# Router logits in the attention phase: packed high and low weight halves in one product, then a matmul against a folding matrix in place of the transposes

A Trainium2 kernel in raw Bass, reviewed for correctness before it was run.

## The reference

~~~python
import numpy as np
import jax
import jax.numpy as jnp
def _softmax(x, axis=-1):
    return jax.nn.softmax(x, axis=axis)
def _gelu(x):
    return jax.nn.gelu(x, approximate=True)
def _silu(x):
    return jax.nn.silu(x)
def _sigmoid(x):
    return jax.nn.sigmoid(x)
def _layernorm(x, axis=-1, eps=1e-05):
    m = jnp.mean(x, axis=axis, keepdims=True)
    v = jnp.var(x, axis=axis, keepdims=True)
    return (x - m) / jnp.sqrt(v + eps)
def _scatter_add(tgt, idx, src, axis=0):
    return tgt.at[idx].add(src)
def _segment_sum(src, seg, n):
    return jax.ops.segment_sum(src, seg, n)
kernel_name = 'mk_seq_postln_d1_jaxref_r4_80aa3b'
def setup_inputs(seed: int=0):
    np.random.seed(seed)
    _w = jnp.asarray
    def _L0_attn_setup():
        import jax, jax.numpy as jnp
        import numpy as np
        GROUP = 64
        MAX_REL = 32
        def _silu(x):
            return x * jax.nn.sigmoid(x)
        def _ln(x, w, b, eps=1e-05):
            m = x.mean(-1, keepdims=True)
            v = ((x - m) ** 2).mean(-1, keepdims=True)
            return (x - m) / jnp.sqrt(v + eps) * w + b
        def _rope(x):
            n, d = (x.shape[-2], x.shape[-1])
            half = d // 2
            pos = jnp.arange(n, dtype=x.dtype)
            inv_freq = 10000.0 ** (-jnp.arange(half, dtype=x.dtype) / half)
            sinusoid = pos[:, None] * inv_freq[None, :]
            sin, cos = (jnp.sin(sinusoid), jnp.cos(sinusoid))
            x1, x2 = (x[..., :half], x[..., half:])
            return jnp.concatenate([x1 * cos - x2 * sin, x2 * cos + x1 * sin], axis=-1)
        key = jax.random.key(seed)
        ks = jax.random.split(key, 8)
        B, N, D, QK, H = (4, 1024, 256, 64, 512)
        s = 0.02
        return {'x': jax.random.normal(ks[0], (B, N, D), dtype=jnp.float32), 'ln1_w': jnp.ones((D,), jnp.float32), 'ln1_b': jnp.zeros((D,), jnp.float32), 'Wqk': jax.random.normal(ks[1], (QK, D), jnp.float32) * s, 'bqk': jnp.zeros((QK,), jnp.float32), 'Wv': jax.random.normal(ks[2], (H, D), jnp.float32) * s, 'bv': jnp.zeros((H,), jnp.float32), 'Wg': jax.random.normal(ks[3], (H, D), jnp.float32) * s, 'bg': jnp.zeros((H,), jnp.float32), 'Wo': jax.random.normal(ks[4], (D, H), jnp.float32) * s, 'bo': jnp.zeros((D,), jnp.float32), 'ln2_w': jnp.ones((D,), jnp.float32), 'ln2_b': jnp.zeros((D,), jnp.float32), 'gamma': jax.random.normal(ks[5], (4, QK), jnp.float32) * 0.02, 'beta': jnp.zeros((4, QK), jnp.float32), 'pos_emb': jax.random.normal(ks[6], (2 * MAX_REL + 1,), jnp.float32)}
    _L0_attn_in = _L0_attn_setup()
    def _L0_ffn_setup():
        import jax, jax.numpy as jnp
        import numpy as np
        import math
        N_EMBD = 256
        HIDDEN = 4 * N_EMBD
        N_EXPERTS = 8
        TOP_K = 2
        B, T = (4, 512)
        def new_gelu(x):
            c = math.sqrt(2.0 / math.pi)
            return 0.5 * x * (1.0 + jnp.tanh(c * (x + 0.044715 * x * x * x)))
        def _moe_forward(x, Wfc_s, bfc_s, Wproj_s, bproj_s, Wr, Wfc, bfc, Wproj, bproj):
            Bb, Tt, C = x.shape
            xf = x.reshape(Bb * Tt, C)
            N = Bb * Tt
            shared = new_gelu(xf @ Wfc_s + bfc_s) @ Wproj_s + bproj_s
            logits = xf @ Wr
            probs = jax.nn.softmax(logits, axis=-1)
            topk_p, topk_i = jax.lax.top_k(probs, TOP_K)
            topk_p = topk_p / jnp.sum(topk_p, axis=-1, keepdims=True)
            gate = jnp.zeros((N, N_EXPERTS), dtype=xf.dtype)
            gate = gate.at[jnp.arange(N)[:, None], topk_i].add(topk_p)
            routed = jnp.zeros_like(xf)
            for e in range(N_EXPERTS):
                h = new_gelu(xf @ Wfc[e] + bfc[e]) @ Wproj[e] + bproj[e]
                routed = routed + h * gate[:, e:e + 1]
            return (shared + routed).reshape(Bb, Tt, C)
        key = jax.random.key(seed)
        ks = jax.random.split(key, 10)
        s = 0.02
        return {'x': jax.random.normal(ks[0], (B, T, N_EMBD), dtype=jnp.float32), 'Wfc_s': jax.random.normal(ks[1], (N_EMBD, HIDDEN), dtype=jnp.float32) * s, 'bfc_s': jnp.zeros((HIDDEN,), dtype=jnp.float32), 'Wproj_s': jax.random.normal(ks[2], (HIDDEN, N_EMBD), dtype=jnp.float32) * s, 'bproj_s': jnp.zeros((N_EMBD,), dtype=jnp.float32), 'Wr': jax.random.normal(ks[3], (N_EMBD, N_EXPERTS), dtype=jnp.float32) * s, 'Wfc': jax.random.normal(ks[4], (N_EXPERTS, N_EMBD, HIDDEN), dtype=jnp.float32) * s, 'bfc': jnp.zeros((N_EXPERTS, HIDDEN), dtype=jnp.float32), 'Wproj': jax.random.normal(ks[5], (N_EXPERTS, HIDDEN, N_EMBD), dtype=jnp.float32) * s, 'bproj': jnp.zeros((N_EXPERTS, N_EMBD), dtype=jnp.float32)}
    _L0_ffn_in = _L0_ffn_setup()
    _d = {'L0_attn_x': _L0_attn_in['x'], 'L0_attn_ln1_w': _L0_attn_in['ln1_w'], 'L0_attn_ln1_b': _L0_attn_in['ln1_b'], 'L0_attn_Wqk': _L0_attn_in['Wqk'], 'L0_attn_bqk': _L0_attn_in['bqk'], 'L0_attn_Wv': _L0_attn_in['Wv'], 'L0_attn_bv': _L0_attn_in['bv'], 'L0_attn_Wg': _L0_attn_in['Wg'], 'L0_attn_bg': _L0_attn_in['bg'], 'L0_attn_Wo': _L0_attn_in['Wo'], 'L0_attn_bo': _L0_attn_in['bo'], 'L0_attn_ln2_w': _L0_attn_in['ln2_w'], 'L0_attn_ln2_b': _L0_attn_in['ln2_b'], 'L0_attn_gamma': _L0_attn_in['gamma'], 'L0_attn_beta': _L0_attn_in['beta'], 'L0_attn_pos_emb': _L0_attn_in['pos_emb'], 'L0_ffn_Wfc_s': _L0_ffn_in['Wfc_s'], 'L0_ffn_bfc_s': _L0_ffn_in['bfc_s'], 'L0_ffn_Wproj_s': _L0_ffn_in['Wproj_s'], 'L0_ffn_bproj_s': _L0_ffn_in['bproj_s'], 'L0_ffn_Wr': _L0_ffn_in['Wr'], 'L0_ffn_Wfc': _L0_ffn_in['Wfc'], 'L0_ffn_bfc': _L0_ffn_in['bfc'], 'L0_ffn_Wproj': _L0_ffn_in['Wproj'], 'L0_ffn_bproj': _L0_ffn_in['bproj']}
    _x0 = _d['L0_attn_x']
    _d['L0_attn_x'] = jax.random.normal(jax.random.fold_in(jax.random.key(seed), 1), (8, 512, 256), dtype=_x0.dtype)
    del _x0
    return _d
def reference(L0_attn_x, L0_attn_ln1_w, L0_attn_ln1_b, L0_attn_Wqk, L0_attn_bqk, L0_attn_Wv, L0_attn_bv, L0_attn_Wg, L0_attn_bg, L0_attn_Wo, L0_attn_bo, L0_attn_ln2_w, L0_attn_ln2_b, L0_attn_gamma, L0_attn_beta, L0_attn_pos_emb, L0_ffn_Wfc_s, L0_ffn_bfc_s, L0_ffn_Wproj_s, L0_ffn_bproj_s, L0_ffn_Wr, L0_ffn_Wfc, L0_ffn_bfc, L0_ffn_Wproj, L0_ffn_bproj):
    def _L0_attn_ref(x, ln1_w, ln1_b, Wqk, bqk, Wv, bv, Wg, bg, Wo, bo, ln2_w, ln2_b, gamma, beta, pos_emb):
        import jax, jax.numpy as jnp
        import numpy as np
        GROUP = 64
        MAX_REL = 32
        def _silu(x):
            return x * jax.nn.sigmoid(x)
        def _ln(x, w, b, eps=1e-05):
            m = x.mean(-1, keepdims=True)
            v = ((x - m) ** 2).mean(-1, keepdims=True)
            return (x - m) / jnp.sqrt(v + eps) * w + b
        def _rope(x):
            n, d = (x.shape[-2], x.shape[-1])
            half = d // 2
            pos = jnp.arange(n, dtype=x.dtype)
            inv_freq = 10000.0 ** (-jnp.arange(half, dtype=x.dtype) / half)
            sinusoid = pos[:, None] * inv_freq[None, :]
            sin, cos = (jnp.sin(sinusoid), jnp.cos(sinusoid))
            x1, x2 = (x[..., :half], x[..., half:])
            return jnp.concatenate([x1 * cos - x2 * sin, x2 * cos + x1 * sin], axis=-1)
        b, n, d = x.shape
        G = GROUP
        x = _ln(x, ln1_w, ln1_b)
        qk = _silu(x @ Wqk.T + bqk)
        v = _silu(x @ Wv.T + bv)
        heads = qk[..., None, :] * gamma + beta
        quad_q, lin_q, quad_k, lin_k = (heads[..., i, :] for i in range(4))
        quad_q, lin_q, quad_k, lin_k = map(_rope, (quad_q, lin_q, quad_k, lin_k))
        g = n // G
        rs = lambda t: t.reshape(b, g, G, t.shape[-1])
        qq, lq, qkk, lk, vg = map(rs, (quad_q, lin_q, quad_k, lin_k, v))
        idx = jnp.arange(G)
        dist = jnp.clip(jnp.abs(idx[:, None] - idx[None, :]), 0, MAX_REL)
        bias = pos_emb[dist]
        quad_att = jnp.einsum('bgid,bgjd->bgij', qq, qkk) / G + bias
        attn = jax.nn.relu(quad_att) ** 2
        quad_out = jnp.einsum('bgij,bgje->bgie', attn, vg)
        lin_kv = jnp.einsum('bgnd,bgne->bde', lk, vg) / n
        lin_out = jnp.einsum('bgnd,bde->bgne', lq, lin_kv)
        qo = quad_out.reshape(b, n, -1)
        lo = lin_out.reshape(b, n, -1)
        gate = _silu(x @ Wg.T + bg)
        out = gate * (qo + lo)
        out = out @ Wo.T + bo
        return _ln(out, ln2_w, ln2_b)
    def _L0_ffn_ref(x, Wfc_s, bfc_s, Wproj_s, bproj_s, Wr, Wfc, bfc, Wproj, bproj):
        import jax, jax.numpy as jnp
        import numpy as np
        import math
        N_EMBD = 256
        HIDDEN = 4 * N_EMBD
        N_EXPERTS = 8
        TOP_K = 2
        B, T = (4, 512)
        def new_gelu(x):
            c = math.sqrt(2.0 / math.pi)
            return 0.5 * x * (1.0 + jnp.tanh(c * (x + 0.044715 * x * x * x)))
        def _moe_forward(x, Wfc_s, bfc_s, Wproj_s, bproj_s, Wr, Wfc, bfc, Wproj, bproj):
            Bb, Tt, C = x.shape
            xf = x.reshape(Bb * Tt, C)
            N = Bb * Tt
            shared = new_gelu(xf @ Wfc_s + bfc_s) @ Wproj_s + bproj_s
            logits = xf @ Wr
            probs = jax.nn.softmax(logits, axis=-1)
            topk_p, topk_i = jax.lax.top_k(probs, TOP_K)
            topk_p = topk_p / jnp.sum(topk_p, axis=-1, keepdims=True)
            gate = jnp.zeros((N, N_EXPERTS), dtype=xf.dtype)
            gate = gate.at[jnp.arange(N)[:, None], topk_i].add(topk_p)
            routed = jnp.zeros_like(xf)
            for e in range(N_EXPERTS):
                h = new_gelu(xf @ Wfc[e] + bfc[e]) @ Wproj[e] + bproj[e]
                routed = routed + h * gate[:, e:e + 1]
            return (shared + routed).reshape(Bb, Tt, C)
        return _moe_forward(x, Wfc_s, bfc_s, Wproj_s, bproj_s, Wr, Wfc, bfc, Wproj, bproj)
    x = L0_attn_x
    x = _layernorm(x + _L0_attn_ref(x, L0_attn_ln1_w, L0_attn_ln1_b, L0_attn_Wqk, L0_attn_bqk, L0_attn_Wv, L0_attn_bv, L0_attn_Wg, L0_attn_bg, L0_attn_Wo, L0_attn_bo, L0_attn_ln2_w, L0_attn_ln2_b, L0_attn_gamma, L0_attn_beta, L0_attn_pos_emb), axis=-1)
    x = _layernorm(x + _L0_ffn_ref(x, L0_ffn_Wfc_s, L0_ffn_bfc_s, L0_ffn_Wproj_s, L0_ffn_bproj_s, L0_ffn_Wr, L0_ffn_Wfc, L0_ffn_bfc, L0_ffn_Wproj, L0_ffn_bproj), axis=-1)
    return x
_drawn_inputs = setup_inputs
def setup_inputs(seed=0):
    import zlib
    import numpy as np
    out = dict(_drawn_inputs(seed))
    spreads = {'L0_attn_ln1_w': (1.0, 0.2),
     'L0_attn_ln1_b': (0.0, 0.1),
     'L0_attn_bqk': (0.0, 2.0),
     'L0_attn_bv': (0.0, 0.1),
     'L0_attn_bg': (0.0, 0.1),
     'L0_attn_bo': (0.0, 0.1),
     'L0_attn_ln2_w': (1.0, 0.2),
     'L0_attn_ln2_b': (0.0, 0.1),
     'L0_attn_beta': (0.0, 0.8),
     'L0_ffn_bfc_s': (0.0, 0.1),
     'L0_ffn_bproj_s': (0.0, 0.1),
     'L0_ffn_bfc': (0.0, 0.323),
     'L0_ffn_bproj': (0.0, 0.1)}
    factors = {'L0_attn_Wqk': 8.0, 'L0_attn_gamma': 8.0}
    for name, (base, spread) in spreads.items():
        noise = np.random.default_rng([zlib.crc32(name.encode()), seed]).standard_normal(out[name].shape)
        drawn = base * np.exp(spread * noise) if base else spread * noise
        out[name] = jnp.asarray(drawn.astype(out[name].dtype))
    for name, factor in factors.items():
        out[name] = (out[name] * factor).astype(out[name].dtype)
    return out
~~~

## The kernel before

This version passed the check below.

Parts that the change does not touch are left out, as marked.

~~~python
from contextlib import ExitStack
import numpy as np
import concourse.bass as bass
from concourse import mybir
F32 = mybir.dt.float32
F32R = mybir.dt.float32r
BF16 = mybir.dt.bfloat16
I32 = mybir.dt.int32
U32 = mybir.dt.uint32
ALU = mybir.AluOpType
ACT = mybir.ActivationFunctionType
AX = mybir.AxisListType.X
P = 128
B, T, D = 8, 512, 256
N = B * T
QK = 64
E = 512
G = 64
MAX_REL = 32
HID = 1024
NE = 8
KD = D // P
KE = E // P
KH = HID // P
TT = T // P
NT = N // P
S = 512
ST = S // P
HS = S // 2
HT = HS // P
SHARED = N // S
FIRST = SHARED - 4
UNITS = (2 * N - NE) // HS + NE
BIG = (UNITS - NE) // 2
SMALL = UNITS - 2 * BIG
assert SMALL >= NE
ROUTED = BIG + SMALL
assert ROUTED % 2 == 0
SLOTS = UNITS * HS
COLS = SLOTS // P
ROW = D + 2
EPS = 1e-5
LO = 32
BR = LO + 1
RSQRT_SEED = float(0x5F3759DF)
BQK, GQ, GK, BQ, BK, L1W, L1B, BG = 0, 2, 4, 6, 8, 10, 12, 14
NVEC = 18
# ... lines 48 to 85 left out
def moments(nc, link, st, mean, var, tmp):
    part = lambda i: st[:, :, i]
    nc.vector.tensor_tensor(mean, part(1), part(4), ALU.add)
    nc.vector.tensor_tensor(tmp, part(1), part(4), ALU.subtract)
    link(nc.vector.tensor_tensor(var, part(2), part(5), ALU.add))
    nc.vector.tensor_scalar(mean, mean, 0.5, None, ALU.mult)
# ... lines 92 to 94 left out
def build(nc, a, out):
    ctx = ExitStack()
    def sem(name):
        return ctx.enter_context(nc.semaphore(name))
    XHL = nc.dram_tensor("x1_parts", (B, P, 2 * KD * T), F32, kind="Internal").ap()
    X1D = nc.dram_tensor("x1_rows", (N, ROW), F32, kind="Internal").ap()
    RES = nc.dram_tensor("residual_sums", (N + S, D), F32, kind="Internal").ap()
    with ctx:
        keep = lambda n, s, t: ctx.enter_context(nc.sbuf_tensor("k_" + n, s, t))
        ident = keep("ident", [P, P], F32)
        ones2 = keep("ones2", [P, P], F32R)
        logits = keep("logits", [P, NT, NE], F32)
        wstage = keep("wstage", [P, 2, KD * HID], F32)
        SHW = 1 - FIRST % 2
# ... lines 109 to 117 left out
        bank = [ctx.enter_context(nc.psum_tensor(f"bank{i}", [P, 512], F32)) for i in range(8)]
        attention(nc, a, locals())
        experts(nc, a, out, locals())
def attention(nc, a, shared):
    ident, ones2, logits = (shared[k] for k in ("ident", "ones2", "logits"))
    wstage, wfc1, wpj1, bpj_raw, bpj = (shared[k] for k in ("wstage", "wfc1", "wpj1", "bpj_raw", "bpj"))
    xTh, xTl, uh, ld_xT = (shared[k] for k in ("xTh", "xTl", "uh", "ld_xT"))
    fc_mm, h_ev, hh_rd, hl_rd, pj_mm, bank = (shared[k] for k in ("fc_mm", "h_ev", "hh_rd", "hl_rd", "pj_mm", "bank"))
    bfc, SHW = shared["bfc"], shared["SHW"]
    XHL, X1D, RES = (shared[k] for k in ("XHL", "X1D", "RES"))
    with ExitStack() as ctx:
        sb = lambda n, s, t=F32: ctx.enter_context(nc.sbuf_tensor("s_" + n, s, t))
        sem = lambda n: ctx.enter_context(nc.semaphore(n))
        pair = lambda n, s: [sb(n + p, s, F32R) for p in "hl"]
        vec = sb("vec", [P, NVEC])
        rope = sb("rope", [P, 2, T])
        offs = sb("offs", [P, 2, T])
        bias = sb("bias", [P, G])
        ln2 = sb("ln2", [P, 2, D])
        wr = sb("wr", [P, KD, NE])
        wqk, wv, wg, wo = (pair(n, s) for n, s in (("wqk", [P, KD, P]), ("wv", [P, KD, E]),
                                                   ("wg", [P, KD, E]), ("wo", [P, KE, D])))
        wrh, wrl = pair("wr", [P, KD, NE])
        bv2 = sb("bv2", [P, E], F32R)
        bo2 = sb("bo2", [P, D], F32R)
        ones_raw = sb("ones_raw", [P, P])
        x_in = sb("x_in", [P, TT, D])
        x_res = sb("x_res", [P, TT, D])
        xn = sb("xn", [P, TT, D])
        xT = sb("xT", [P, KD, T])
        v = sb("v", [P, TT, E])
        qk = sb("qk", [P, 2, T])
        qkr = sb("qkr", [P, 2, T])
        heads = sb("heads", [P, 2, T])
        kT = sb("kT", [P, TT, P])
        att = sb("att", [P, TT, P])
        kvh, kvl = pair("kv", [P, E])
        lq = sb("lq", [P, T], F32R)
        u = sb("u", [P, KE, T])
        ul = sb("ul", [P, KE, T], F32R)
        z = sb("z", [P, TT, D])
        lgT = sb("lgT", [P, T])
        x1 = sb("x1", [P, TT, D])
        x1T = sb("x1T", [P, KD, T])
        x1h, x1l = pair("x1", [P, KD, T])
        st = sb("st", [P, 2 * TT, 6])
        mean = sb("mean", [P, 2 * TT])
# ... lines 165 to 173 left out
        raw_bv, raw_bo = raw[0:BR, 3584:3584 + E], shared["bpj_raw"][1 - SHW]
        ld_v0, ld_c0, ld_c1, ld_c = sem("norm_consts_loaded"), sem("bias_rows_loaded"), sem("rope_loaded"), sem("consts_loaded")
        ld_w = [sem(f"{n}_loaded") for n in ("wqk", "wv", "wg", "wo")]
        ld_x, ld_r = sem("x_loaded"), sem("residual_loaded")
        ld_s = sem("shared_weights_loaded")
        filled = sem("spare_rows_filled")
        wh_rd, wl_rd, split_s = sem("weights_hi_ready"), sem("weights_lo_ready"), sem("shared_weights_split")
        dve_own, scale_rd = sem("vector_own"), sem("scales_ready")
        xn_ready, xT_mm, xT_ev, xTh_rd, xTl_rd = (sem(n) for n in ("xn_ready", "xT_transposed", "xT_evacuated", "xTh_ready", "xTl_ready"))
        v_mm, v_ev, q_mm, q_ev, qkr_rd, heads_rd = (sem(n) for n in ("v_product", "v_ready", "qk_product", "qk_ready", "qk_roped", "heads_ready"))
        o_mm, o_ev, g_mm, g_ev = (sem(n) for n in ("o_product", "o_evacuated", "gate_product", "gate_ready"))
        lqh_rd, lql_rd, lq_rd, kvl_rd = (sem(n) for n in ("lin_q_hi_ready", "lin_q_lo_ready", "lin_q_lo_moved", "kv_lo_ready"))
        kT_mm, kT_ev, sc_mm, att_rd, kv_mm, kv_ev = (sem(n) for n in ("kT_transposed", "kT_ready", "scores_product", "att_ready", "kv_product", "kv_ready"))
        u_mm, u_ml, uh_rd, ul_rd = (sem(n) for n in ("u_product", "u_gated", "uh_ready", "ul_ready"))
        res_rd, res_used, x1_rd, x1T_mm, x1T_ev, lt_mm, lt_ev, lg_mm, lg_ev = (sem(n) for n in (
            "residual_ready", "residual_used", "x1_ready", "x1T_transposed", "x1T_evacuated", "logits_product", "logits_evacuated",
            "logits_transposed", "logits_ready"))
        x1h_rd, x1l_rd, sh_st, x1_st = (sem(n) for n in ("x1h_ready", "x1l_ready", "parts_stored", "x1_stored"))
        tab_rd, zeroed = sem("tables_ready"), sem("bias_tiles_zeroed")
        block = ctx.enter_context(nc.Block())
        x_view = a["x"].rearrange("(b t p) d -> b p t d", b=B, p=P)
        x1_view = X1D[:, 0:D].rearrange("(b t p) d -> b p t d", b=B, p=P)
        res_view = RES[0:N, :].rearrange("(b t p) d -> b p t d", b=B, p=P)
        CONSTS = 6
        def stages(b):
            is_main, ahead = (not is_int(b) or b < B), (not is_int(b) or b < B - 1)
            return is_main, ahead, not is_int(b) or 1 <= b <= B, not is_int(b) or 2 <= b <= B + 1
        def steps(engine, step, last_in_loop=B - 1, end=B + 2):
            for b in range(3):
                step(b)
            with engine.Fori(3, last_in_loop) as b:
                step(b)
            for b in range(last_in_loop, end):
                step(b)
        def bidx(ap, b):
            return ap[bass.ds(b, 1)].rearrange("b p t d -> (b p) t d")
        weights, raws = (wqk, wv, wg, wo), (raw_qk, raw_v, raw_g, raw_o)
        @block.sync
        def _(sp):
            sp.dma_start(x_in[:, :, :], bidx(x_view, 0)).then_inc(ld_x, 16)
            def load(done, *pairs):
                for dst, src in pairs:
                    sp.dma_start(dst, src).then_inc(done, 16)
            load(ld_v0, (vec[:, :], a["vec"]), (ident[:, :], a["ident"]))
            load(ld_w[0], (raw_qk, a["wqk"]))
            load(ld_w[1], (raw_v, a["wv"]))
            load(ld_c0, (raw_bv, a["rows"][:, 0, :]), (raw_bo[:, :], a["rows"][:, 1, 0:D]), (ones_raw[:, :], a["ones"]))
            load(ld_c1, (rope[:, :, :], a["rope"]))
            load(ld_w[2], (raw_g, a["wg"]))
            sp.wait_ge(xn_ready, 1)
            sp.dma_start(x_in[:, :, :], bidx(x_view, 1)).then_inc(ld_x, 16)
            load(ld_w[3], (raw_o, a["wo"]))
            load(ld_c, (ln2[:, :, :], a["ln2"]), (wr[:, :, :], a["wr"]),
                 (bfc[SHW][:, :], a["bfc"][NE]), (bpj_raw[SHW][:, :], a["bproj"][NE]))
            skew = a["ext"][G - 1:G - 1 + (2 * G - 2) * G].rearrange("(j n) -> j n", n=2 * G - 2)[:, 0:G]
            for h in range(2):
                sp.dma_start(bias[h * G:(h + 1) * G, :], skew).then_inc(ld_c, 16)
            def first_parts(n):
                done, dst = (((g_mm, 4 * B), (xTh[:, :, :], xTl[:, :, :])), ((o_mm, 2 * B), (uh[:, 0:KD, :], uh[:, KD:, :])))[n]
                sp.wait_ge(*done)
                sp.wait_ge(sh_st, 32 * (B - 2))
                for q in range(2):
                    sp.dma_start(dst[q].bitcast(F32), XHL[n].rearrange("p (q k n) -> q p k n", q=2, k=KD)[q]).then_inc(ld_xT[n], 16)
            def step(b):
                main, ahead, o, last = stages(b)
                if is_int(b) and b >= B:
                    first_parts(b - B)
                if o:
                    need(sp, res_used, b - 1)
                    sp.dma_start(x_res[:, :, :], bidx(x_view, b - 1)).then_inc(ld_r, 16)
                c = b - 2
# ... lines 245 to 255 left out
                if last:
                    dst = XHL[bass.ds(c, 1)].rearrange("b p n -> (b p) n")
                    sp.wait_ge(x1h_rd, 2 * c + 2)
                    sp.dma_start(dst[:, 0:KD * T], x1h[:, :, :].bitcast(F32).rearrange("p k n -> p (k n)")).then_inc(sh_st, 16)
                    sp.wait_ge(x1l_rd, 2 * c + 2)
                    sp.dma_start(dst[:, KD * T:], x1l[:, :, :].bitcast(F32).rearrange("p k n -> p (k n)")).then_inc(sh_st, 16)
                if is_int(b) and b == 0:
                    sp.wait_ge(ld_c, 16 * CONSTS)
                    sp.dma_start(RES[N:, :].rearrange("(p r) d -> p r d", p=P),
                                 ln2[:, 0:1, :].to_broadcast([P, ST, D])).then_inc(filled, 16)
                if is_int(b) and b == 0:
                    sp.wait_ge(wl_rd, 4)
                    sp.dma_start(wstage[:, :, :], a["wall"][NE]).then_inc(ld_s, 16)
            steps(sp, step, B - 2)
            sp.wait_ge(x1_st, 32 * B)
            sp.wait_ge(sh_st, 32 * B)
            sp.wait_ge(filled, 16)
        @block.gpsimd
        def _(pool):
            for tile in (bv2, bo2, *bpj):
                nc.gpsimd.memset(tile[:, :].bitcast(F32), 0.0).then_inc(zeroed, 1)
            nc.gpsimd.memset(lgT[:, :], 0.0)
            nc.gpsimd.memset(att[:, :, :], 0.0).then_inc(tab_rd, 1)
            pool.wait_ge(ld_s, 16)
            for c in range(2):
                w = (wfc1, wpj1)[c]
                src = wstage[:, c, :].rearrange("p (k n) -> p k n", k=w[0].shape[1])
                nc.gpsimd.tensor_scalar(w[0][:, :, :], src, 1.0, 0.0, ALU.mult, ALU.add).then_inc(split_s, 1)
                pool.wait_ge(split_s, 2 * c + 1)
                nc.gpsimd.tensor_tensor(w[1][:, :, :], src, w[0][:, :, :].bitcast(F32), ALU.subtract).then_inc(split_s, 1)
            pool.wait_ge(split_s, 4)
        @block.scalar
        def _(act):
            copy = lambda o, i: nc.scalar.activation(o, i, ACT.Copy)
            def weights_hi(n):
                act.wait_ge(ld_w[n], 16)
                copy(weights[n][0][:], raws[n]).then_inc(wh_rd, 1)
            def x_transposed(b):
                for c in range(KD):
# ... lines 295 to 297 left out
                for c in range(KD):
                    act.wait_ge(xT_ev, 2 * b + c + 1)
                    copy(xTh[:, c, :], xT[:, c, :]).then_inc(xTh_rd, 1)
            def normed(o, i, k, done):
                for t in range(TT):
# ... lines 303 to 305 left out
            def expert_chunk(j):
# ... lines 307 to 310 left out
                need(act, pj_mm, j - 3)
                copy(e_hh[j % 4], e_h[j % 2]).then_inc(hh_rd, 1)
            def beside(*chunks):
                for j in chunks:
                    expert_chunk(j)
            def step(b):
                main, ahead, o, last = stages(b)
                at = lambda n: is_int(b) and b == n
                def keys():
                    act.wait_ge(heads_rd, 2 * b + 2)
                    copy(lq[QK:P, :], heads[QK:P, 0, :]).then_inc(lqh_rd, 1)
                    act.wait_ge(kT_mm, b + 1)
                    copy(kT[:, :, :].rearrange("p t (o n) -> p t o n", o=2),
                         bank[4][:, :].rearrange("p (t o n) -> p t o n", t=TT, o=2)[:, :, 1:2, :].to_broadcast([P, TT, 2, QK])).then_inc(kT_ev, 1)
                if main:
# ... lines 326 to 337 left out
                if not is_int(b) or b >= 3:
                    act.wait_ge(lg_mm, b - 2)
                    copy(logits[:, bass.ds((b - 3) * TT, TT), :], bank[7][:, :].rearrange("p (t n) -> p t n", t=TT)[:, :, 0:NE]).then_inc(lg_ev, 1)
                if last:
                    act.wait_ge(scale_rd, b + 2)
# ... lines 343 to 368 left out
                if last:
                    for k in range(KD):
                        act.wait_ge(x1T_mm, 2 * c + k + 1)
                        need(act, x1l_rd, 2 * (c - 1) + k + 1)
                        copy(x1T[:, k, :], bank[4 + k][:, :]).then_inc(x1T_ev, 1)
                    need(act, sh_st, 32 * c)
                    for k in range(KD):
                        act.wait_ge(x1T_ev, 2 * c + k + 1)
                        copy(x1h[:, k, :], x1T[:, k, :]).then_inc(x1h_rd, 1)
                if main:
                    for m in range(KE):
                        act.wait_ge(u_ml, 4 * b + m + 1)
                        copy(uh[:, m, :], u[:, m, :]).then_inc(uh_rd, 1)
                if at(B):
                    beside(2)
                if at(B + 1):
                    beside(6)
                if last:
                    act.wait_ge(lt_mm, c + 1)
                    copy(lgT[0:NE, :], bank[7][0:NE, :]).then_inc(lt_ev, 1)
                if at(B):
                    beside(3, 4, 5)
            weights_hi(0)
            act.wait_ge(scale_rd, 1)
            normed(xn, x_in, 0, xn_ready)
            act.wait_ge(ld_v0, 32)
            x_transposed(0)
            for n in (1, 2, 3):
                weights_hi(n)
            steps(act, step, end=B + 3)
        @block.vector
        def _(dve):
            link = Links(dve, dve_own)
            tt = nc.vector.tensor_tensor
            stt = nc.vector.scalar_tensor_tensor
            def norm(o, i, k):
                return nc.vector.tensor_scalar(o, i, mean[:, k:k + 1], rs[:, k:k + 1], ALU.subtract, ALU.mult)
            def rstd(lo, hi):
                moments(nc, link, st[:, lo:hi, :], mean[:, lo:hi], var[:, lo:hi], tmp[:, lo:hi])
# ... lines 408 to 416 left out
            def xT_rest(b):
                for c in range(KD):
                    dve.wait_ge(xTh_rd, 2 * b + c + 1)
                    tt(xTl[:, c, :], xT[:, c, :], xTh[:, c, :].bitcast(F32), ALU.subtract).then_inc(xTl_rd, 1)
            def bias_rows(dst, src):
                link(nc.vector.tensor_copy(dst, src))
                tt(dst[LO:BR], src[LO:BR], dst[LO:BR].bitcast(F32), ALU.subtract).then_inc(tab_rd, 1)
            def beside(*chunks):
                for j in chunks:
                    dve.wait_ge(hh_rd, j + 1)
                    tt(e_hl[j % 4], e_h[j % 2], e_hh[j % 4].bitcast(F32), ALU.subtract).then_inc(hl_rd, 1)
            def step(b):
                main, ahead, o, last = stages(b)
# ... lines 430 to 458 left out
                if o:
# ... lines 460 to 466 left out
                    for t in range(TT):
                        stt(z[:, t, :], yo[t], mean[:, TT + t:TT + t + 1], ln2[:, 0, :], ALU.subtract, ALU.mult).then_inc(o_ev, 1)
                    dve.wait_ge(o_ev, 4 * b)
                    dve.wait_ge(res_rd, b)
# ... lines 471 to 473 left out
                if main:
                    dve.wait_ge(lqh_rd, b + 1)
                    tt(qkr[QK:P, 1, :], heads[QK:P, 0, :], lq[QK:P, :].bitcast(F32), ALU.subtract).then_inc(lql_rd, 1)
                    if is_int(b) and b == 0:
                        dve.wait_ge(ld_c, 16 * CONSTS)
                    dve.wait_ge(sc_mm, b + 1)
                    sc = bank[5][:, :].rearrange("p (t n) -> p t n", t=TT)
# ... lines 481 to 489 left out
                    dve.wait_ge(kv_ev, b + 1)
                    stt(kvl[:, :], bank[6][:, :], 1.0 / T, kvh[:, :].bitcast(F32), ALU.mult, ALU.subtract).then_inc(kvl_rd, 1)
                if ahead:
                    xT_rest(b + 1)
                def x1_rest():
                    for k in range(KD):
                        dve.wait_ge(x1h_rd, 2 * c + k + 1)
                        tt(x1l[:, k, :], x1T[:, k, :], x1h[:, k, :].bitcast(F32), ALU.subtract).then_inc(x1l_rd, 1)
                def rest(m):
                    dve.wait_ge(uh_rd, 4 * b + m + 1)
                    tt(ul[:, m, :], u[:, m, :], uh[:, m, :].bitcast(F32), ALU.subtract).then_inc(ul_rd, 1)
                if main:
                    for m in range(KE):
# ... lines 503 to 518 left out
            def weights_lo(n):
                dve.wait_ge(wh_rd, n + 1)
                tt(weights[n][1][:], raws[n], weights[n][0][:].bitcast(F32), ALU.subtract).then_inc(wl_rd, 1)
            weights_lo(0)
            xT_rest(0)
            weights_lo(1)
            dve.wait_ge(ld_c0, 48)
            nc.vector.tensor_copy(ones2[:, :], ones_raw[:, :])
            dve.wait_ge(zeroed, 4)
            bias_rows(bv2[0:BR, :], raw_bv)
            weights_lo(2)
            dve.wait_ge(ld_v0, 32)
            dve.wait_ge(ld_c1, 16)
            for k, c in enumerate((BQ, BK)):
                link(nc.vector.tensor_scalar(offs[:, k, :], rope[:, 0, :], vec[:, c:c + 1], None, ALU.mult))
                link(stt(offs[:, k, :], rope[:, 1, :], vec[:, c + 1:c + 2], offs[:, k, :], ALU.mult, ALU.add))
            step(0)
            weights_lo(3)
            bias_rows(bo2[0:BR, :], raw_bo[:, :])
            dve.wait_ge(ld_c, 16 * CONSTS)
            bias_rows(bpj[SHW][0:BR, :], bpj_raw[SHW][:, :])
            link(nc.vector.tensor_copy(wrh[:, :, :], wr[:, :, :]))
            tt(wrl[:, :, :], wr[:, :, :], wrh[:, :, :].bitcast(F32), ALU.subtract).then_inc(tab_rd, 1)
            step(1)
            step(2)
            with dve.Fori(3, B - 1) as b:
                link.enter(b, 3, STEP_LINKS)
                step(b)
                link.leave()
            link.end(B - 4)
            for b in range(B - 1, B + 2):
                step(b)
        @block.tensor
        def _(pe):
            mm, tr = nc.tensor.matmul, nc.tensor.transpose
            def three(o, wh, wl, xh, xl, start, stop):
                mm(o, wh, xl, start=start, stop=False)
                mm(o, wl, xh, start=False, stop=False)
                return mm(o, wh, xh, start=False, stop=stop)
            def transposes(src, banks, done):
                for c in range(KD):
                    for t in range(TT):
                        last = tr(bank[banks[c]][:, t * P:(t + 1) * P], src[:, t, c * P:(c + 1) * P], ident[:, :])
                    last.then_inc(done, 1)
            def fc(j):
                if j == 0:
                    pe.wait_ge(ld_xT[0], 32)
                    pe.wait_ge(split_s, 4)
                    pe.wait_ge(tab_rd, 5)
                need(pe, h_ev, j - 1)
                rows = slice(j * P, (j + 1) * P)
                for k in range(KD):
                    last_i = three(bank[j % 2][:, :], wfc1[0][:, k, rows], wfc1[1][:, k, rows], xTh[:, k, :], xTl[:, k, :],
                                   k == 0, k == KD - 1)
                last_i.then_inc(fc_mm, 1)
            def proj(j):
                pe.wait_ge(hl_rd, j + 1)
                for t in range(TT):
                    out = bank[2 + t // 2][:, t % 2 * D:t % 2 * D + D]
                    cols = slice(t * P, (t + 1) * P)
                    if j == 0:
                        mm(out, ones2[:, :], bpj[SHW][:, :], start=t % 2 == 0, stop=False, skip_group_check=True)
                    for p, (hs, w) in enumerate(((e_hh, 1), (e_hl, 0), (e_hh, 0))):
                        last_i = mm(out, hs[j % 4][:, cols], wpj1[w][:, j, :], start=False, stop=j == KH - 1 and p == 2,
                                    skip_group_check=True)
                last_i.then_inc(pj_mm, 1)
            def beside(*chunks):
# ... lines 586 to 589 left out
            def step(b):
# ... lines 591 to 595 left out
                if main:
# ... lines 597 to 601 left out
                    for k in range(KD):
                        last_i = three(bank[5][:, :], wqk[0][:, k, :], wqk[1][:, k, :], xTh[:, k, :], xTl[:, k, :], k == 0, k == KD - 1)
                    last_i.then_inc(q_mm, 1)
                    if at(0):
                        pe.wait_ge(wl_rd, 2)
                        pe.wait_ge(tab_rd, 2)
                    for t in range(TT):
                        if t:
                            need(pe, u_ml, 4 * (b - 1) + t)
                        cols = slice(t * P, (t + 1) * P)
                        mm(bank[t][:, :], ones2[:, :], bv2[:, :], start=True, stop=False)
                        for k in range(KD):
                            last_i = three(bank[t][:, :], xTh[:, k, cols], xTl[:, k, cols], wv[0][:, k, :], wv[1][:, k, :],
                                           False, k == KD - 1)
                        last_i.then_inc(v_mm, 1)
                if not is_int(b) or b >= 3:
                    pe.wait_ge(lt_ev, b - 2)
                    for t in range(TT):
                        last_i = tr(bank[7][:, t * P:(t + 1) * P], lgT[:, t * P:(t + 1) * P], ident[:, :])
                    last_i.then_inc(lg_mm, 1)
                if o:
                    if at(1):
                        pe.wait_ge(wl_rd, 4)
                        pe.wait_ge(tab_rd, 3)
                    pe.wait_ge(ul_rd, 4 * b)
                    for t in range(TT):
                        if t == 2:
                            need(pe, lg_ev, c)
                        cols = slice(t * P, (t + 1) * P)
                        out = bank[6 + t // 2][:, t % 2 * D:t % 2 * D + D]
                        mm(out, ones2[:, :], bo2[:, :], start=True, stop=False)
                        for m in range(KE):
                            last_i = three(out, uh[:, m, cols], ul[:, m, cols], wo[0][:, m, :], wo[1][:, m, :], False, m == KE - 1)
                        if t % 2:
                            last_i.then_inc(o_mm, 1)
                def keys_and_scores():
                    need(pe, u_ml, 4 * b)
                    pe.wait_ge(heads_rd, 2 * b + 1)
                    for t in range(TT):
                        last_i = tr(bank[4][:, t * P:(t + 1) * P], heads[:, 1, t * P:(t + 1) * P], ident[:, :])
                    last_i.then_inc(kT_mm, 1)
                    pe.wait_ge(heads_rd, 2 * b + 2)
                    for t in range(TT):
                        cols = slice(t * P, (t + 1) * P)
                        last_i = mm(bank[5][:, cols], heads[0:QK, 1, cols], heads[0:QK, 0, cols], start=True, stop=True)
                    last_i.then_inc(sc_mm, 1)
                def gate():
                    if at(0):
                        pe.wait_ge(wl_rd, 3)
                    for m in range(KE):
                        pe.wait_ge(v_ev, 4 * b + m + 1)
                        rows = slice(m * P, (m + 1) * P)
                        for k in range(KD):
                            last_i = three(bank[m][:, :], wg[0][:, k, rows], wg[1][:, k, rows], xTh[:, k, :], xTl[:, k, :],
                                           k == 0, k == KD - 1)
                        last_i.then_inc(g_mm, 1)
                if main:
# ... lines 659 to 662 left out
                    for t in range(TT):
                        last_i = mm(bank[6][:, :], kT[:, t, :], v[:, t, :], start=t == 0, stop=t == TT - 1)
                    last_i.then_inc(kv_mm, 1)
                if ahead:
# ... lines 667 to 679 left out
                if main:
                    pe.wait_ge(kvl_rd, b + 1)
                    pe.wait_ge(lq_rd, 16 * b + 16)
                    for m in range(KE):
# ... lines 684 to 688 left out
                        out = bank[1 + m]
                        mm(out[:, :], kvh[:, rows], lq[:, :], start=True, stop=False)
                        mm(out[:, :], kvl[:, rows], lq[:, :], start=False, stop=False)
                        for t in range(TT):
                            cols = slice(t * P, (t + 1) * P)
                            last_i = mm(out[:, cols], v[:, t, rows], att[:, t, :], start=False, stop=t == TT - 1)
                        last_i.then_inc(u_mm, 1)
                if at(B):
                    beside(2)
                if at(B + 1):
                    beside(6)
                if last:
                    if at(2):
                        pe.wait_ge(tab_rd, 5)
                    pe.wait_ge(x1l_rd, 2 * c + 2)
                    if ahead:
                        pe.wait_ge(xT_ev, 2 * (b + 1) + 1)
                    if at(B):
                        pe.wait_ge(o_ev, 4 * B)
                    if at(B + 1):
                        pe.wait_ge(lg_ev, c)
                    for k in range(KD):
                        last_i = three(bank[7][0:NE, :], wrh[:, k, :], wrl[:, k, :], x1h[:, k, :], x1l[:, k, :], k == 0, k == KD - 1)
                    last_i.then_inc(lt_mm, 1)
                if at(B):
                    beside(3, 4, 5)
                if at(B + 2):
                    for j in (5, 6, 7):
                        proj(j)
            pe.wait_ge(ld_v0, 32)
            pe.wait_ge(xn_ready, 1)
            transposes(xn, (7, 0), xT_mm)
            steps(pe, step, end=B + 3)
STEP_LINKS, BLOCK_LINKS, SMALL_LINKS = 33, 10, 6
def experts(nc, a, out, shared):
    ident, ones2, logits = (shared[k] for k in ("ident", "ones2", "logits"))
    wstage, wfc1, wpj1, bfc, bpj_raw, bpj = (shared[k] for k in ("wstage", "wfc1", "wpj1", "bfc", "bpj_raw", "bpj"))
    xTh, xTl, uh, ld_xT = (shared[k] for k in ("xTh", "xTl", "uh", "ld_xT"))
    fc_mm, h_ev, hh_rd, hl_rd, pj_mm, bank = (shared[k] for k in ("fc_mm", "h_ev", "hh_rd", "hl_rd", "pj_mm", "bank"))
    XHL, X1D, RES = (shared[k] for k in ("XHL", "X1D", "RES"))
    with ExitStack() as ctx:
        sb = lambda n, s, t=F32: ctx.enter_context(nc.sbuf_tensor("s_" + n, s, t))
        sem = lambda n: ctx.enter_context(nc.semaphore(n))
        SHW = shared["SHW"]
# ... lines 733 to 744 left out
        RING = 4
# ... lines 746 to 777 left out
        ld_tri = sem("masks_loaded")
        ld_c, gates_rd, gates_st = sem("route_consts_loaded"), sem("gates_ready"), sem("gates_stored")
        ld_w = [sem(f"expert_{n}_loaded") for n in ("fc", "pj")]
        ld_b, ld_xb, ld_y = [sem(f"expert_biases_loaded{i}") for i in range(2)], sem("slots_loaded"), [sem(f"results_loaded{i}") for i in range(B)]
# ... lines 782 to 798 left out
        PLAIN = [("fc", j) for j in range(KH)]
        FIRST_T = PLAIN[0:6] + [("T", 0), ("T", 1)] + PLAIN[6:8]
        LATE = range(FIRST + ROUTED, SHARED + ROUTED)
        WITH_T = PLAIN[0:4] + [("T", 0)] + PLAIN[4:6] + [("T", 1)] + PLAIN[6:8]
# ... lines 803 to 812 left out
        PIECES = [("sum", (0, 1)), ("statistics", (0, 1)), ("rstd", (0, 1)), ("sum", (2, 3)), ("statistics", (2, 3)), ("rstd", (2, 3)),
                  ("statistics", (4,)), ("statistics", (5,)), ("rstd", (4, 5)), ("statistics", (6,)), ("rstd", (6,)),
                  ("statistics", (7,)), ("rstd", (7,))]
        AFTER = [(1, 0), (1, 2), (1, 3), (1, 5), (1, 6), (1, 7), (2, 2), (3, 2), (3, 3), (3, 4), (3, 5)]
        SUMS = {(LATE[0] + n, j): piece for (n, j), piece in zip(AFTER, PIECES)}
        NORMS = {(LATE[0] + n, j): b for b, (n, j) in enumerate([(1, 5), (1, 6), (2, 1), (2, 3), (3, 5), (3, 6), (3, 7)])}
        assert len(LATE) == 4 and FIRST == 4
        HOT = 2 * NT // KH
        def order(blocks_fn, engine):
# ... lines 822 to 825 left out
            blocks_fn(FIRST + 1, side(1), WITH_T, 0, r=1, r_next=2)
            for first, rounds, small in ((2, (BIG - 3) // 2, False), (BIG + 1, (SMALL - 3) // 2, True)):
                with engine.Fori(0, rounds) as m:
                    for i in range(2):
# ... lines 830 to 836 left out
        def _(sp):
            def parts(n, i):
                src = XHL[bass.ds(n, 1)].rearrange("b p (q n) -> (b p) q n", q=2)
                for q, dst in enumerate((xh, xl)):
                    sp.dma_start(dst[i][:, :, :].bitcast(F32).rearrange("p k n -> p (k n)"), src[:, q, :]).then_inc(ld_xT[i], 16)
            sp.dma_start(cst[:, :], a["route"]).then_inc(ld_c, 16)
            sp.dma_start(tri[:, :, :], a["tri"]).then_inc(ld_tri, 16)
            for n in range(2, FIRST):
# ... lines 845 to 862 left out
            expert(1, side(1))
            for first, rounds, small in ((2, (BIG - 3) // 2, False), (BIG + 1, (SMALL - 3) // 2, True)):
                with sp.Fori(0, rounds) as m:
                    for i in range(2):
# ... lines 867 to 885 left out
            sp.wait_ge(o_out, 16 * B)
        @block.gpsimd
        def _(pool):
            def gather(r, i):
# ... lines 890 to 912 left out
        def _(act):
# ... lines 914 to 950 left out
            def normed(b):
                act.wait_ge(st_rd, [b in rows_ for kind, rows_ in PIECES if kind == "rstd"].index(True) + 1)
                for t in range(TT):
                    at = b * TT + t
# ... lines 955 to 965 left out
        def _(dve):
# ... lines 967 to 971 left out
            def shifted_logits():
                link(red(cnt[:, 0, :], logits[:, :, :], AX, ALU.max))
                tt(rt[0][:, :, :], logits[:, :, :].rearrange("p t e -> p e t"), per_expert(cnt[:, 0, :]), ALU.subtract).then_inc(d_rd, 1)
            def probabilities():
                dve.wait_ge(e_rd, 1)
# ... lines 977 to 1070 left out
            def split_piece(r, i, piece, small):
# ... lines 1072 to 1080 left out
                else:
                    link(nc.vector.tensor_copy(w[0], src))
                tt(w[1], src, w[0].bitcast(F32), ALU.subtract).then_inc(w_rd[c], 1)
            def slots_meta(r, i, small):
                nt = size(r, small)
# ... lines 1086 to 1096 left out
                link(nc.vector.tensor_copy(bpj[i][0:BR, :], bpj_raw[i][:, :]))
                tt(bpj[i][LO:BR, :], bpj_raw[i][LO:BR, :], bpj[i][LO:BR, :].bitcast(F32), ALU.subtract).then_inc(bpj_rd, 1)
            def masks():
                dve.wait_ge(ld_tri, 16)
# ... lines 1101 to 1144 left out
            def tokens(n, i, plan, bank0, r=None, r_next=None, small=False):
                for k, (kind, j) in enumerate(plan):
                    cols = slice(0, P * (ST if r is None else size(r, small)))
                    if kind == "T":
                        cols = slice(0, size(r_next, small) * P)
                        dve.wait_ge(xh_rd, r_next * 2 + j + 1)
                        tt(xl[1 - i][:, j, cols], fcb[(bank0 + k) % 4][:, cols], xh[1 - i][:, j, cols].bitcast(F32), ALU.subtract).then_inc(xl_rd, 1)
                        continue
                    dve.wait_ge(hh_rd, n * KH + j + 1)
                    tt(hl[j % RING][:, cols], h[j % 2][:, cols], hh[j % RING][:, cols].bitcast(F32), ALU.subtract).then_inc(hl_rd, 1)
                    if is_int(n) and n == 1 and (n, j) in beside:
                        beside[n, j]()
# ... lines 1157 to 1181 left out
            probabilities()
            dve.wait_ge(ld_c, 16)
            order(counted, dve)
            shared_result(LATE[-1], LATE[-1] % 2)
# ... lines 1186 to 1192 left out
        def _(pe):
# ... lines 1194 to 1225 left out
            def tokens(n, i, plan, bank0, r=None, r_next=None, small=False):
                w = buffer(n, i, r)
                before = PLAIN if r is None else FIRST_T if is_int(r) and r == 0 else WITH_T
                for k, (kind, j) in enumerate(plan):
# ... lines 1230 to 1264 left out
                    if is_int(n) and n == 1 and j == 4:
# ... lines 1266 to 1269 left out
                        mm(c[:, 0:NE * NT], trib[:, 0, :], both[:, :], start=True, stop=True)
                        mm(c[:, NE * NT:], trib[:, 1, :], both[:, :], start=True, stop=True).then_inc(cum_mm, 1)
                    if j >= 2:
                        project(n, i, j - 2, r, small)
# ... lines 1274 to 1292 left out
KEY = 0
MOST = N // HS
FULL = KEY + NE
BEFORE = FULL + MOST
BLOCK = BEFORE + NE * NE
TOK = BLOCK + BIG
IOTA = TOK + NT
SPARE = IOTA + P + COLS
ROW_NO = SPARE + COLS
CODE = ROW_NO + 1
GO_ON = CODE + 2 * NT
# ... lines 1304 to 1324 left out
def layout(i):
    f = {k: np.asarray(v) for k, v in i.items()}
    A, F = "L0_attn_", "L0_ffn_"
# ... lines 1328 to 1346 left out
    return {"x": f[A + "x"].reshape(N, D), "vec": vec, "wqk": wqk, "wv": chunks(f[A + "Wv"].T), "wg": chunks(f[A + "Wg"].T),
            "wo": chunks(f[A + "Wo"].T), "rows": rows, "ext": np.tile(ext, G),
            "ln2": np.repeat(np.stack([f[A + "ln2_w"], f[A + "ln2_b"]])[None], P, 0), "wr": chunks(f[F + "Wr"]),
            "wall": wall, "bfc": bfc, "bproj": bproj}
def kernel(**inputs):
# ... lines 1352 to 1355 left out
    aps = {k: nc.dram_tensor(k, v.shape, mybir.dt.from_np(v.dtype), kind="ExternalInput").ap() for k, v in arrays.items()}
    out = nc.dram_tensor("out", (N, D), F32, kind="ExternalOutput").ap()
# ... lines 1358 to 1361 left out
~~~

## The change

The router product kept its weights in two F32R tiles and ran three matmuls per contraction chunk, then transposed an 8-row result. The new code packs the high and low weight parts side by side in `wr_parts`, so one 16-row matmul against `x1h` gives both the high and the low product. A second matmul adds the `x1l` term to the first eight rows. The transposes become fp32 matmuls against `fold`, two stacked 8x8 identities over zeros, which transpose the logits and add the two halves at once.

~~~diff
--- before.py
+++ after.py
@@ -136,9 +136,10 @@
         ln2 = sb("ln2", [P, 2, D])
         wr = sb("wr", [P, KD, NE])
         wqk, wv, wg, wo = (pair(n, s) for n, s in (("wqk", [P, KD, P]), ("wv", [P, KD, E]),
                                                    ("wg", [P, KD, E]), ("wo", [P, KE, D])))
-        wrh, wrl = pair("wr", [P, KD, NE])
+        wr_parts = sb("wr_parts", [P, KD, 2 * NE], F32R)
+        fold = sb("fold", [P, NE])
         bv2 = sb("bv2", [P, E], F32R)
         bo2 = sb("bo2", [P, D], F32R)
         ones_raw = sb("ones_raw", [P, P])
         x_in = sb("x_in", [P, TT, D])
@@ -188,14 +189,14 @@
         res_rd, res_used, x1_rd, x1T_mm, x1T_ev, lt_mm, lt_ev, lg_mm, lg_ev = (sem(n) for n in (
             "residual_ready", "residual_used", "x1_ready", "x1T_transposed", "x1T_evacuated", "logits_product", "logits_evacuated",
             "logits_transposed", "logits_ready"))
         x1h_rd, x1l_rd, sh_st, x1_st = (sem(n) for n in ("x1h_ready", "x1l_ready", "parts_stored", "x1_stored"))
-        tab_rd, zeroed = sem("tables_ready"), sem("bias_tiles_zeroed")
+        tab_rd, zeroed, fold_zeroed = sem("tables_ready"), sem("bias_tiles_zeroed"), sem("fold_zeroed")
         block = ctx.enter_context(nc.Block())
         x_view = a["x"].rearrange("(b t p) d -> b p t d", b=B, p=P)
         x1_view = X1D[:, 0:D].rearrange("(b t p) d -> b p t d", b=B, p=P)
         res_view = RES[0:N, :].rearrange("(b t p) d -> b p t d", b=B, p=P)
-        CONSTS = 6
+        CONSTS = 8
         def stages(b):
             is_main, ahead = (not is_int(b) or b < B), (not is_int(b) or b < B - 1)
             return is_main, ahead, not is_int(b) or 1 <= b <= B, not is_int(b) or 2 <= b <= B + 1
         def steps(engine, step, last_in_loop=B - 1, end=B + 2):
@@ -225,8 +226,11 @@
             load(ld_w[3], (raw_o, a["wo"]))
             load(ld_c, (ln2[:, :, :], a["ln2"]), (wr[:, :, :], a["wr"]),
                  (bfc[SHW][:, :], a["bfc"][NE]), (bpj_raw[SHW][:, :], a["bproj"][NE]))
             skew = a["ext"][G - 1:G - 1 + (2 * G - 2) * G].rearrange("(j n) -> j n", n=2 * G - 2)[:, 0:G]
+            sp.wait_ge(fold_zeroed, 1)
+            for q in range(2):
+                sp.dma_start(fold[q * NE:(q + 1) * NE, :], a["ident"][0:NE, 0:NE]).then_inc(ld_c, 16)
             for h in range(2):
                 sp.dma_start(bias[h * G:(h + 1) * G, :], skew).then_inc(ld_c, 16)
             def first_parts(n):
                 done, dst = (((g_mm, 4 * B), (xTh[:, :, :], xTl[:, :, :])), ((o_mm, 2 * B), (uh[:, 0:KD, :], uh[:, KD:, :])))[n]
@@ -273,8 +277,9 @@
         @block.gpsimd
         def _(pool):
             for tile in (bv2, bo2, *bpj):
                 nc.gpsimd.memset(tile[:, :].bitcast(F32), 0.0).then_inc(zeroed, 1)
+            nc.gpsimd.memset(fold[:, :], 0.0).then_inc(fold_zeroed, 1)
             nc.gpsimd.memset(lgT[:, :], 0.0)
             nc.gpsimd.memset(att[:, :, :], 0.0).then_inc(tab_rd, 1)
             pool.wait_ge(ld_s, 16)
             for c in range(2):
@@ -384,9 +389,9 @@
                 if at(B + 1):
                     beside(6)
                 if last:
                     act.wait_ge(lt_mm, c + 1)
-                    copy(lgT[0:NE, :], bank[7][0:NE, :]).then_inc(lt_ev, 1)
+                    copy(lgT[0:2 * NE, :], bank[7][0:2 * NE, :]).then_inc(lt_ev, 1)
                 if at(B):
                     beside(3, 4, 5)
             weights_hi(0)
             act.wait_ge(scale_rd, 1)
@@ -536,10 +541,10 @@
             weights_lo(3)
             bias_rows(bo2[0:BR, :], raw_bo[:, :])
             dve.wait_ge(ld_c, 16 * CONSTS)
             bias_rows(bpj[SHW][0:BR, :], bpj_raw[SHW][:, :])
-            link(nc.vector.tensor_copy(wrh[:, :, :], wr[:, :, :]))
-            tt(wrl[:, :, :], wr[:, :, :], wrh[:, :, :].bitcast(F32), ALU.subtract).then_inc(tab_rd, 1)
+            link(nc.vector.tensor_copy(wr_parts[:, :, 0:NE], wr[:, :, :]))
+            tt(wr_parts[:, :, NE:], wr[:, :, :], wr_parts[:, :, 0:NE].bitcast(F32), ALU.subtract).then_inc(tab_rd, 1)
             step(1)
             step(2)
             with dve.Fori(3, B - 1) as b:
                 link.enter(b, 3, STEP_LINKS)
@@ -616,9 +621,9 @@
                         last_i.then_inc(v_mm, 1)
                 if not is_int(b) or b >= 3:
                     pe.wait_ge(lt_ev, b - 2)
                     for t in range(TT):
-                        last_i = tr(bank[7][:, t * P:(t + 1) * P], lgT[:, t * P:(t + 1) * P], ident[:, :])
+                        last_i = mm(bank[7][:, t * P:t * P + NE], lgT[:, t * P:(t + 1) * P], fold[:, :], start=True, stop=True)
                     last_i.then_inc(lg_mm, 1)
                 if o:
                     if at(1):
                         pe.wait_ge(wl_rd, 4)
@@ -707,9 +712,10 @@
                         pe.wait_ge(o_ev, 4 * B)
                     if at(B + 1):
                         pe.wait_ge(lg_ev, c)
                     for k in range(KD):
-                        last_i = three(bank[7][0:NE, :], wrh[:, k, :], wrl[:, k, :], x1h[:, k, :], x1l[:, k, :], k == 0, k == KD - 1)
+                        mm(bank[7][0:2 * NE, :], wr_parts[:, k, :], x1h[:, k, :], start=k == 0, stop=False)
+                        last_i = mm(bank[7][0:NE, :], wr_parts[:, k, 0:NE], x1l[:, k, :], start=False, stop=k == KD - 1)
                     last_i.then_inc(lt_mm, 1)
                 if at(B):
                     beside(3, 4, 5)
                 if at(B + 2):
~~~

## The check

The check is the build for the chip, then a run in the instruction-level simulator with its race detector on. The run must end, and the outputs must be finite and agree with the reference within bounds. The ways it can end:

A. it passes
B. a data race: two accesses to the same memory (SBUF, PSUM or DRAM) that nothing orders, a PSUM bank conflict among them
C. a semaphore race: a wait that different increments can meet, or an increment or clear that is not ordered with a wait and can change what the wait sees
D. deadlock or hang: instructions wait on each other for ever, whether the build finds the cycle, the simulator stops, or the run times out
E. NaN or inf turns up in an output or on the way
F. wrong values: finite, but they differ from the reference by more than the check allows
G. a read of memory that was never written or still holds another tile's data, or an access out of bounds
H. the build refuses the kernel: no space, an operand or instruction that the hardware rules do not allow, or a check of the builder such as low-precision accumulation
I. the chip stops the program with an error

## The review, before the run

**`fold` initialisation and visibility.** The pool engine zeroes the tile with `.then_inc(fold_zeroed, 1)`, and SP runs `sp.wait_ge(fold_zeroed, 1)` before the two DMAs into rows 0:8 and 8:16. That write after write is ordered. PE has no wait of its own on `ld_c`, but at step 2 it runs `pe.wait_ge(tab_rd, 5)`. The five increments are the pool's `att` memset and the DVE's `bv2`, `bo2`, `bpj` and `wr_parts`. The last two follow `dve.wait_ge(ld_c, 16 * CONSTS)`, so `tab_rd` at 5 implies that `fold` has landed. PE first reads `fold` at step 3.

**`ld_c` count.** Four loads (`ln2`, `wr`, `bfc`, `bpj_raw`), two for `fold` and two for `bias` make eight DMAs, or 128. `CONSTS = 8` matches. The visible waits all use the full total, so no partial count can be met by the wrong DMA.

**Deadlock.** SP's new wait needs only five pool memsets that wait on nothing. The DVE's wait on `ld_c` in step 0 still needs only SP progress. Safe.

**`wr_parts`.** The high half is written under `link`, then the low half reads it and raises `tab_rd`. The number of `link` calls is unchanged and they lie outside the loop, so `STEP_LINKS` still holds. Both matmul operands stay F32R.

**Bank 7, product.** At k=0 `mm(bank[7][0:2 * NE, :], ..., start=k == 0, ...)` overwrites 16 rows over all 512 columns. The 8-row matmul then adds to columns already written. The Trainium skill's PSUM page puts the start flag's clearing at bank by 32-partition quadrant, and only the first matmul carries it here. At k=1 both matmuls accumulate. Rows 0:8 hold wh·xh + wh·xl and rows 8:16 hold wl·xh: the same three products as before.

**Bank 7, fold.** Four matmuls with `start=True, stop=True` write columns t·128 to t·128+8. ACT reads exactly `[:, :, 0:NE]` of each 128-column group, so the unwritten columns do not matter. A later start clears bits but not data, and the scores in bank 5 already use four such groups.

**Bank 7, ordering.** PE waits for `lt_ev` b-2 before the fold, and ACT waits for `lg_mm` b-2. The output projection waits for `lg_ev` at t == 2, and step B+1 waits for `lg_ev` before its product. The waits on `xT_ev` and, at B, `o_ev` are unchanged. Sixteen rows lie in the same quadrant as eight, so no new bank conflict arises.

**`lgT`.** It is fully zeroed before `tab_rd`, and ACT then writes rows 0:16. Rows 16:128 are zero in both `lgT` and `fold`, so no NaN enters. Its next overwrite waits on an `lt_mm` that follows the fold matmuls in PE order.

**Shapes and numerics.** `lgT[:, 128].T @ fold[128, 8]` gives [128, 8], with fp32 operands as in the scores matmul. The multiplications are by 1 or 0, and one fp32 addition moves out of the accumulation. The change in rounding is far below the usual gap between the second and third expert.

**Space.** The old pair took 128 bytes per partition. The new tiles take 128 + 32, plus one semaphore. The full allocation is not visible, but growth this small is unlikely to matter.

**Least trust.** The accumulation group opens over 16 partitions, but only an 8-partition matmul carries `stop`, without `skip_group_check`. A checker that tracked open groups per partition would see rows 8:16 still open when the fold starts. The existing `u` product is a partial precedent: it opens on `out[:, :]` and stops only on the last 128 columns. That rules out strict per-element closing, though it covers columns rather than partitions. By the quadrant rule, the 8-row stop lies in the same zero region as the 16-row start. The same page says that the stop flag has no hardware effect.

A 0.80, B 0.03, C 0.01, D 0.01, E 0.01, F 0.03, G 0.03, H 0.07, I 0.01

Forecast: A.

## The result

The version passed the check.

## An earlier try

An earlier version of this change failed with a semaphore race:

~~~text
SemaphoreRace: DVE (I-748) increments semaphore 166:tables_ready from 1 to 2 and is not ordered after SP (I-70)'s wait for it >= 1, which can be met by Pool (I-214) (incremented it to 1) and also by this update: on hardware the wait may pass after either.
~~~

From that version to this one:

~~~diff
--- before.py
+++ after.py
@@ -184,19 +184,19 @@
         v_mm, v_ev, q_mm, q_ev, qkr_rd, heads_rd = (sem(n) for n in ("v_product", "v_ready", "qk_product", "qk_ready", "qk_roped", "heads_ready"))
         o_mm, o_ev, g_mm, g_ev = (sem(n) for n in ("o_product", "o_evacuated", "gate_product", "gate_ready"))
         lqh_rd, lql_rd, lq_rd, kvl_rd = (sem(n) for n in ("lin_q_hi_ready", "lin_q_lo_ready", "lin_q_lo_moved", "kv_lo_ready"))
         kT_mm, kT_ev, sc_mm, att_rd, kv_mm, kv_ev = (sem(n) for n in ("kT_transposed", "kT_ready", "scores_product", "att_ready", "kv_product", "kv_ready"))
         u_mm, u_ml, uh_rd, ul_rd = (sem(n) for n in ("u_product", "u_gated", "uh_ready", "ul_ready"))
         res_rd, res_used, x1_rd, x1T_mm, x1T_ev, lt_mm, lt_ev, lg_mm, lg_ev = (sem(n) for n in (
             "residual_ready", "residual_used", "x1_ready", "x1T_transposed", "x1T_evacuated", "logits_product", "logits_evacuated",
             "logits_transposed", "logits_ready"))
         x1h_rd, x1l_rd, sh_st, x1_st = (sem(n) for n in ("x1h_ready", "x1l_ready", "parts_stored", "x1_stored"))
-        tab_rd, zeroed = sem("tables_ready"), sem("bias_tiles_zeroed")
+        tab_rd, zeroed, fold_zeroed = sem("tables_ready"), sem("bias_tiles_zeroed"), sem("fold_zeroed")
         block = ctx.enter_context(nc.Block())
         x_view = a["x"].rearrange("(b t p) d -> b p t d", b=B, p=P)
         x1_view = X1D[:, 0:D].rearrange("(b t p) d -> b p t d", b=B, p=P)
         res_view = RES[0:N, :].rearrange("(b t p) d -> b p t d", b=B, p=P)
         CONSTS = 8
         def stages(b):
             is_main, ahead = (not is_int(b) or b < B), (not is_int(b) or b < B - 1)
             return is_main, ahead, not is_int(b) or 1 <= b <= B, not is_int(b) or 2 <= b <= B + 1
         def steps(engine, step, last_in_loop=B - 1, end=B + 2):
@@ -221,19 +221,19 @@
             load(ld_c0, (raw_bv, a["rows"][:, 0, :]), (raw_bo[:, :], a["rows"][:, 1, 0:D]), (ones_raw[:, :], a["ones"]))
             load(ld_c1, (rope[:, :, :], a["rope"]))
             load(ld_w[2], (raw_g, a["wg"]))
             sp.wait_ge(xn_ready, 1)
             sp.dma_start(x_in[:, :, :], bidx(x_view, 1)).then_inc(ld_x, 16)
             load(ld_w[3], (raw_o, a["wo"]))
             load(ld_c, (ln2[:, :, :], a["ln2"]), (wr[:, :, :], a["wr"]),
                  (bfc[SHW][:, :], a["bfc"][NE]), (bpj_raw[SHW][:, :], a["bproj"][NE]))
             skew = a["ext"][G - 1:G - 1 + (2 * G - 2) * G].rearrange("(j n) -> j n", n=2 * G - 2)[:, 0:G]
-            sp.wait_ge(tab_rd, 1)
+            sp.wait_ge(fold_zeroed, 1)
             for q in range(2):
                 sp.dma_start(fold[q * NE:(q + 1) * NE, :], a["ident"][0:NE, 0:NE]).then_inc(ld_c, 16)
             for h in range(2):
                 sp.dma_start(bias[h * G:(h + 1) * G, :], skew).then_inc(ld_c, 16)
             def first_parts(n):
                 done, dst = (((g_mm, 4 * B), (xTh[:, :, :], xTl[:, :, :])), ((o_mm, 2 * B), (uh[:, 0:KD, :], uh[:, KD:, :])))[n]
                 sp.wait_ge(*done)
                 sp.wait_ge(sh_st, 32 * (B - 2))
                 for q in range(2):
@@ -272,20 +272,20 @@
                     sp.dma_start(wstage[:, :, :], a["wall"][NE]).then_inc(ld_s, 16)
             steps(sp, step, B - 2)
             sp.wait_ge(x1_st, 32 * B)
             sp.wait_ge(sh_st, 32 * B)
             sp.wait_ge(filled, 16)
         @block.gpsimd
         def _(pool):
             for tile in (bv2, bo2, *bpj):
                 nc.gpsimd.memset(tile[:, :].bitcast(F32), 0.0).then_inc(zeroed, 1)
+            nc.gpsimd.memset(fold[:, :], 0.0).then_inc(fold_zeroed, 1)
             nc.gpsimd.memset(lgT[:, :], 0.0)
-            nc.gpsimd.memset(fold[:, :], 0.0)
             nc.gpsimd.memset(att[:, :, :], 0.0).then_inc(tab_rd, 1)
             pool.wait_ge(ld_s, 16)
             for c in range(2):
                 w = (wfc1, wpj1)[c]
                 src = wstage[:, c, :].rearrange("p (k n) -> p k n", k=w[0].shape[1])
                 nc.gpsimd.tensor_scalar(w[0][:, :, :], src, 1.0, 0.0, ALU.mult, ALU.add).then_inc(split_s, 1)
                 pool.wait_ge(split_s, 2 * c + 1)
                 nc.gpsimd.tensor_tensor(w[1][:, :, :], src, w[0][:, :, :].bitcast(F32), ALU.subtract).then_inc(split_s, 1)
             pool.wait_ge(split_s, 4)
~~~

## Which parts matter

Each of these was run through the same check:

- the change without its part at lines 277 to 388 (from `nc.gpsimd.memset(lgT[:, :], 0.0)`) of the kernel before: deadlocked ("DeadlockException: Deadlock detected! / simulate(): machine quiescent with 13 timeline(s) still parked — deadlock: /   core 0 I-1791: parked on SemWait { wait: SyncWait { sync_type: semaphore, id: 146, ant_name: Some("att_ready"), wait_mode: sem_ge_imm, wait_value: Some(1), wait_reg: None }, receive_overhead_ns: 12 }")

## Why

**Zeroing `fold` before its DMAs.** This place decided the change. The Pool engine raises `fold_zeroed` on the memset itself, and SP runs `sp.wait_ge(fold_zeroed, 1)` before the two DMAs into rows 0:8 and 8:16. In the code shown, that semaphore has one increment and one wait, so nothing else can meet the wait.

The earlier try waited with `sp.wait_ge(tab_rd, 1)`. `tab_rd` is also raised by the DVE, first in `bias_rows(bv2[0:BR, :], raw_bv)`. That line waits for `ld_c0` and for four increments of `zeroed`. The four cover `bv2`, `bo2` and the two `bpj` tiles, but not `fold`. On hardware the DVE's increment could therefore have released SP before the `fold` memset, which could then overwrite the identity rows. The tool reported the ambiguous wait: Pool's increment could meet it "and also by this update". The step to the passing version gave the memset its own increment and pointed SP's wait at it.

**The wait needs its increment.** One run left out a part that holds both the `fold` memset and the wider `lgT` copy, and it deadlocked. In SP's code the wait stands after four `ld_c` loads and before the two `fold` and two `bias` loads. With no increment, SP stops there and `ld_c` ends at 4 · 16 = 64. The DVE's step 0 holds `dve.wait_ge(ld_c, 16 * CONSTS)`, which is 128, ahead of its wait on the scores. The parked wait on `att_ready` fits this chain, though the lines that raise and wait for it are left out. The run does not test the copy.

**`CONSTS`.** Eight DMAs of 16 give 128. Left at 6, the DVE's wait would be for 96 out of 128, and increments from any of the eight DMAs could fill it before all had landed. Not run.

**PE's view of the tables.** `pe.wait_ge(tab_rd, 5)` at step 2 needs all five increments. The DVE's last two follow its full wait on `ld_c`. PE's first product with `wr_parts` comes after that wait, and its first read of `fold` comes one step later.

**The packed product.** `start=k == 0` sits on the 16-row matmul alone. By the Trainium skill's PSUM page, a start clears the written bits of a whole bank over the 32-partition quadrants it touches. A second start on the 8-row matmul would have overwritten the `x1h` product already in rows 0:8 instead of adding to it. Not run.

**The fold.** `lgT` is zeroed in full and ACT fills rows 0:16. `fold` is zero below row 16, so the sum over 128 rows adds exactly the two halves. Left at `lgT[0:NE, :]`, the copy would drop the low-weight term without any NaN. Not run alone.

**Bank 7.** The fold waits for `lt_ev`, ACT waits for `lg_mm`, and the next writers wait for `lg_ev`. ACT reads `[:, :, 0:NE]`, exactly the columns that the fold writes.

**Not settled.** No run isolates the product's start and stop flags, the wider copy or the router's numeric margin. The pass shows only that together they stay within bounds.

## On a chip

A simulator pass leaves open how the chip keeps the written bits when a 16-row and an 8-row matmul share one accumulation group. The Trainium skill's PSUM page (bits per quadrant and column, stop flag without effect) supports this use, since both lie in one quadrant and only the first carries start. The chip's rounding of the fp32 fold, and so its effect on close expert choices, rests on nothing shown.

## The review in hindsight

The forecast was right. The deciding step was the one on `fold`: it paired the memset's `.then_inc(fold_zeroed, 1)` with SP's wait, then followed `ld_c` through `tab_rd` at 5 to PE's first read. Its deadlock line, "five pool memsets that wait on nothing", named the dependency that the left-out run broke.

One gap is real. The review called the order safe without saying that `fold_zeroed` has a single incrementer, which is the property that the earlier try lacked. The code shows it: `tab_rd` is raised by both Pool and DVE, while `fold_zeroed` appears once with `then_inc`.

The sentence that the rounding change is "far below the usual gap between the second and third expert" carried no number. The pass fits it but does not measure it.

The place given least trust, a group that opens on 16 rows and stops on 8, was accepted by the build and the simulator.

## What to carry to other kernels

When a new wait is put on a semaphore that several engines raise, list every set of increments that could bring it to the awaited value; if there is more than one, or if it holds no increment that follows the guarded write, change the wait, for instance by giving that write its own semaphore. A wait for 1 on a shared counter whose increments nothing orders says that somebody has arrived, not who. When a wait is added in the middle of a queue of loads, check that its increment is in place and needs nothing that is queued behind the wait. When loads are added to a counted semaphore, recount the total that every waiter uses.
